# A change to a kernel

A Trainium2 kernel in raw Bass for eight cores. Each change is traced through the code before it is run; then its result is given, and at the end why.

## The inputs

From the reference program:

~~~python
kernel_name = 'mk_seq_preln_d1_jaxref_1024_be196f'
def setup_inputs(seed: int = 0):
    np.random.seed(seed)
    _w = jnp.asarray
    def _L0_attn_setup():
        import jax, jax.numpy as jnp
        import numpy as np
        B, T, E = (2, 2048, 1024)
        H, DH = (16, 64)
        DKV = 256
        DR = 32
        def _rope(x):
            d = x.shape[-1]
            t = x.shape[-2]
            half = d // 2
            inv = 1.0 / 10000.0 ** (jnp.arange(half, dtype=jnp.float32) / half)
            ang = jnp.arange(t, dtype=jnp.float32)[:, None] * inv[None, :]
            cos, sin = (jnp.cos(ang), jnp.sin(ang))
            x1, x2 = (x[..., :half], x[..., half:])
            return jnp.concatenate([x1 * cos - x2 * sin, x2 * cos + x1 * sin], axis=-1)
        key = jax.random.key(seed)
        ks = jax.random.split(key, 9)
        s = 0.02
        return {'x': jax.random.normal(ks[0], (B, T, E), dtype=jnp.float32), 'Wq': jax.random.normal(ks[1], (E, H * DH), dtype=jnp.float32) * s, 'Wqr': jax.random.normal(ks[2], (E, H * DR), dtype=jnp.float32) * s, 'Wkr': jax.random.normal(ks[3], (E, DR), dtype=jnp.float32) * s, 'Wkvd': jax.random.normal(ks[4], (E, DKV), dtype=jnp.float32) * s, 'Wku': jax.random.normal(ks[5], (DKV, H * DH), dtype=jnp.float32) * s, 'Wvu': jax.random.normal(ks[6], (DKV, H * DH), dtype=jnp.float32) * s, 'Wo': jax.random.normal(ks[7], (E, E), dtype=jnp.float32) * s, 'lobo_log': jnp.zeros((H,), dtype=jnp.float32)}
    _L0_attn_in = _L0_attn_setup()
    def _L0_ffn_setup():
        import jax, jax.numpy as jnp
        import numpy as np
        HIDDEN = 1024
        INNER = 4096
        def _weight_quant(w):
            scale = 1.0 / jnp.clip(jnp.mean(jnp.abs(w)), 1e-05)
            wq = jnp.clip(jnp.round(w * scale), -1.0, 1.0) / scale
            return w + jax.lax.stop_gradient(wq - w)
        def _act_quant(x):
            scale = 127.0 / jnp.clip(jnp.max(jnp.abs(x), axis=-1, keepdims=True), 1e-05)
            xq = jnp.clip(jnp.round(x * scale), -128.0, 127.0) / scale
            return x + jax.lax.stop_gradient(xq - x)
        def _bitlinear(x, w):
            return jnp.einsum('bsi,oi->bso', _act_quant(x), _weight_quant(w))
        key = jax.random.key(seed)
        k0, k1, k2, k3 = jax.random.split(key, 4)
        x = jax.random.normal(k0, (4, 2048, HIDDEN), dtype=jnp.float32)
        w_gate = jax.random.normal(k1, (INNER, HIDDEN), dtype=jnp.float32) / np.sqrt(HIDDEN)
        w_up = jax.random.normal(k2, (INNER, HIDDEN), dtype=jnp.float32) / np.sqrt(HIDDEN)
        w_down = jax.random.normal(k3, (HIDDEN, INNER), dtype=jnp.float32) / np.sqrt(INNER)
        return {'x': x, 'w_gate': w_gate, 'w_up': w_up, 'w_down': w_down}
    _L0_ffn_in = _L0_ffn_setup()
    _d = {
        "L0_attn_x": _L0_attn_in["x"],
        "L0_attn_Wq": _L0_attn_in["Wq"],
        "L0_attn_Wqr": _L0_attn_in["Wqr"],
        "L0_attn_Wkr": _L0_attn_in["Wkr"],
        "L0_attn_Wkvd": _L0_attn_in["Wkvd"],
        "L0_attn_Wku": _L0_attn_in["Wku"],
        "L0_attn_Wvu": _L0_attn_in["Wvu"],
        "L0_attn_Wo": _L0_attn_in["Wo"],
        "L0_attn_lobo_log": _L0_attn_in["lobo_log"],
        "L0_ffn_w_gate": _L0_ffn_in["w_gate"],
        "L0_ffn_w_up": _L0_ffn_in["w_up"],
        "L0_ffn_w_down": _L0_ffn_in["w_down"],
    }
    _x0 = _d["L0_attn_x"]
    _d["L0_attn_x"] = jax.random.normal(jax.random.fold_in(jax.random.key(seed), 1), (16, 2048, 1024), dtype=_x0.dtype)
    del _x0
    return _d
~~~

## The kernel

This version passes the check below. Parts that the changes do not touch are left out, as marked.

~~~python
import math
from contextlib import ExitStack
import numpy as np
import ml_dtypes
import concourse.bass as bass
import concourse.mybir as mybir
from concourse.bass_utils import run_bass_kernel_spmd
F32 = mybir.dt.float32
BF16 = mybir.dt.bfloat16
FP8 = mybir.dt.float8e4
U32 = mybir.dt.uint32
AF = mybir.ActivationFunctionType
ALU = mybir.AluOpType
AX = mybir.AxisListType
NCORE = 8
SEQ = 2
T = 2048
E = 1024
H, DH, DR, DKV = 16, 64, 32, 256
INNER = 4096
NST = 16
NTILE = SEQ * NST
NPAIR = H // 2
SCALE = 1.0 / math.sqrt(DH + DR)
EPS = 1e-5
NEG = -1.0e30
MAGIC = 1.5 * 2.0 ** 23
def host_constants():
# ... lines 29 to 42 left out
    c["c_tabk"] = np.concatenate(
        [np.tile(cos, (4, 1)), np.tile(sin, (4, 1))],
        axis=1).astype(np.float32)
    return c
def build_program():
# ... lines 48 to 51 left out
    def din(name, shape, dtype):
        d[name] = nc.dram_tensor(name, shape, dtype, kind="ExternalInput").ap()
    def dscr(name, shape, dtype):
        return nc.dram_tensor(name, shape, dtype, kind="Internal").ap()
# ... lines 56 to 71 left out
    out_d = nc.dram_tensor("out", [SEQ, T, E], F32, kind="ExternalOutput").ap()
# ... lines 73 to 75 left out
    def sb(name, shape, dtype, scope=ctx):
        return scope.enter_context(nc.sbuf_tensor(name, shape, dtype))
    def pst(name, shape, dtype, scope=ctx):
        return scope.enter_context(nc.psum_tensor(name, shape, dtype))
    def sem(name):
        return ctx.enter_context(nc.semaphore(name))
    def sems(name, n):
        return [sem("%s%d" % (name, b)) for b in range(n)]
    def need(eng, s, n):
        if n > 0:
            eng.wait_ge(s, n)
    class Own:
        def __init__(self, name):
            self.s = sem(name)
            self.n = 0
        def count(self, inst):
            self.n += 1
            return inst.then_inc(self.s, 1)
        def settle(self, eng):
            if self.n:
                eng.wait_ge(self.s, self.n)
# ... lines 97 to 111 left out
        def _(sync):
            for name, buf in (("c_ident", c_ident), ("c_mask", c_mask),
                              ("c_onesf", c_onesf), ("lobo4", lb4)):
                sync.dma_start(out=buf[:], in_=d[name]).then_inc(const_in, 16)
            sync.wait_ge(const_in, 16 * 4)
        @blk.scalar
        def _(scalar):
            scalar.wait_ge(const_in, 16 * 4)
            scalar.activation(out=c4[:], in_=lb4[:],
                              func=AF.Exp).then_inc(lobo_exp, 1)
        @blk.vector
        def _(vector):
            vown.count(vector.memset(epsc[:], EPS))
    att = ExitStack()
    hT = sb("hT", [128, 8 * T], BF16, att)
    V = sb("V", [128, NST * E], BF16, att)
# ... lines 128 to 134 left out
    QT = [[sb("QT%d%d" % (b, h), [128, T], BF16, att) for h in range(2)]
          for b in range(2)]
    KT = [[sb("KT%d%d" % (b, h), [128, T], BF16, att) for h in range(2)]
          for b in range(2)]
    tabq = sb("tabq", [128, T], F32, att)
    S = pst("S", [128, 4096], F32, att)
# ... lines 141 to 156 left out
    def q_matmuls(tensor, ps, P, hd, c):
        for k in range(8):
            a = 256 * k + 128 * hd
            mm = tensor.matmul(
                out=ps[:, 0:512], lhsT=wqb[P % 2][:, a:a + 128],
                rhs=hT[:, T * k + 512 * c:T * k + 512 * (c + 1)],
                start=(k == 0), stop=(k == 7))
        return mm
    def k_matmuls(tensor, ps, p, hd, c):
        for k in range(2):
            a = E * k + 64 * (2 * p + hd)
            mm = tensor.matmul(
                out=ps[0:64, 0:512], lhsT=wku[:, a:a + 64],
                rhs=latT[:, T * k + 512 * c:T * k + 512 * (c + 1)],
                start=(k == 0), stop=(k == 1))
        return mm
    def q_evict(vector, ps, P, hd, c):
        vector.tensor_tensor(QT[P % 2][hd][:, 512 * c:512 * (c + 1)],
                             ps[:, 0:512], tabq[:, 512 * c:512 * (c + 1)],
                             ALU.mult).then_inc(q_ev, 1)
    def k_evict(scalar, ps, P, hd, c):
        scalar.copy(out=KT[P % 2][hd][0:64, 512 * c:512 * (c + 1)],
                    in_=ps[0:64, 0:512]).then_inc(k_ev, 1)
    def load_wq(sync, P):
        p = P % NPAIR
        sync.dma_start(
            out=wq32[:].rearrange("p (k n) -> p k n", k=8),
            in_=d["wqp"].rearrange("(k p) n -> p k n", p=128)[
                :, :, 256 * p:256 * (p + 1)]).then_inc(wq_in, 16)
    def stage_prologue(s):
        sc = ExitStack()
        xb = [sb("xb%d_%d" % (s, b), [128, E], F32, sc) for b in range(3)]
        hb = [sb("hb%d_%d" % (s, b), [128, E], BF16, sc) for b in range(2)]
        tabk = sb("tabk%d" % s, [128, 2 * T], F32, sc)
        kra = sb("kra%d" % s, [128, 512], F32, sc)
# ... lines 192 to 202 left out
        with nc.Block() as blk:
            @blk.sync
            def _(sync):
                def load_x(i):
                    sync.dma_start(
                        out=xb[i % 3][:],
                        in_=d["x"][s, 128 * i:128 * i + 128, :]).then_inc(
                            a_x_in[i % 3], 16)
# ... lines 211 to 227 left out
                for i in range(NST):
                    I = NST * s + i
# ... lines 230 to 236 left out
                    if i == 4:
                        sync.wait_ge(wq_bf, P0 + 1)
                        load_wq(sync, P0 + 1)
                    if s == 0 and 6 <= i < 14:
                        k = i - 6
                        need(sync, a_wo, k - 1)
                        sync.dma_start(
                            out=wo32[k % 2][:],
                            in_=d["wo"][128 * k:128 * k + 128, :]).then_inc(
                                a_wo_in[k % 2], 16)
                    if s == 0 and 8 <= i:
                        k = i - 8
                        sync.wait_ge(a_wo, k + 1)
# ... lines 250 to 276 left out
            def _(vector):
                def stats(i):
                    I = NST * s + i
                    vector.wait_ge(a_x_in[i % 3],
                                   16 * ((6 if i % 3 == 0 else 5) * s
                                         + i // 3 + 1))
                    for f in range(2):
# ... lines 284 to 292 left out
                def hidden(i):
                    I = NST * s + i
                    vector.wait_ge(a_std, I + 1)
                    vown.count(vector.reciprocal(rs[:, i:i + 1],
                                                 sd[:, i:i + 1]))
                    vown.settle(vector)
                    need(vector, a_hT[i % 2], 16 * (I // 2))
                    vector.tensor_scalar(
                        out=hb[i % 2][:], in0=xb[i % 3][:],
                        scalar1=mv[:, 2 * i:2 * i + 1],
                        scalar2=rs[:, i:i + 1], op0=ALU.subtract,
                        op1=ALU.mult).then_inc(a_h, 1)
                def rope(c):
                    g = 4 * s + c
                    if c == 0:
                        vector.wait_ge(a_w_in[5], 16 * (s + 1))
                    vector.wait_ge(a_kr_ps, g + 1)
                    vown.count(vector.tensor_tensor(
                        kra[64:128, :], S[64:128, 1024:1536],
                        tabk[64:128, 512 * c:512 * (c + 1)], ALU.mult))
                    vector.tensor_tensor(
                        krb[64:128, :], S[64:128, 1536:2048],
                        tabk[64:128, T + 512 * c:T + 512 * (c + 1)],
                        ALU.mult).then_inc(a_kr, 1)
                    vown.settle(vector)
                    vector.wait_ge(a_kr, g + 1)
                    vector.tensor_tensor(
                        KT[0][0][64:128, 512 * c:512 * (c + 1)],
                        kra[64:128, :], krb[64:128, :],
                        ALU.add).then_inc(a_krd, 1)
                    vector.wait_ge(a_krd, g + 1)
                    for b, h in ((0, 1), (1, 0), (1, 1)):
                        vown.count(vector.tensor_copy(
                            out=KT[b][h][64:128, 512 * c:512 * (c + 1)],
                            in_=KT[0][0][64:128, 512 * c:512 * (c + 1)]))
                stats(0)
                for i in range(1, NST):
                    stats(i)
                    hidden(i - 1)
                    if i in (8, 12):
                        rope(i // 4 - 2)
                hidden(NST - 1)
                for c in (2, 3):
                    rope(c)
                if s == 0:
                    vector.wait_ge(a_tab, 16)
                for m in range(8):
                    c, hd = divmod(m, 2)
                    vector.wait_ge(q_ps, 8 * P0 + m + 1)
                    q_evict(vector, S[:, 3584:4096], P0, hd, c)
                if s == 1:
                    vector.wait_ge(w_sum, 1)
                    vown.count(vector.tensor_scalar(
                        out=mw[:, 0:3], in0=S[:, 0:3],
                        scalar1=1.0 / (INNER * E), scalar2=EPS, op0=ALU.mult,
                        op1=ALU.max))
                    vown.settle(vector)
                    vector.reciprocal(sw[:, 0:3], mw[:, 0:3]).then_inc(
                        w_mean, 1)
            @blk.scalar
            def _(scalar):
                def roots(c):
                    for i in range(4 * c, 4 * c + 4):
                        scalar.wait_ge(a_st, NST * s + i + 1)
                        scalar.activation(
                            out=sd[:, i:i + 1], in_=mv[:, 2 * i + 1:2 * i + 2],
                            func=AF.Sqrt, bias=epsc[:, 0:1]).then_inc(
                                a_std, 1)
                def evict(c):
                    g = 4 * s + c
                    scalar.wait_ge(a_lat_ps, g + 1)
                    scalar.copy(
                        out=latT3[:, :, 512 * c:512 * (c + 1)],
                        in_=S[:, 0:1024].rearrange("p (k t) -> p k t", k=2)
                    ).then_inc(a_lat, 1)
                    for i in range(4 * c, 4 * c + 4):
                        scalar.wait_ge(a_v_ps, NST * s + i + 1)
                        scalar.copy(out=V[:, E * i:E * (i + 1)],
                                    in_=S[:, 2048:3072]).then_inc(a_v, 1)
                if s == 0:
                    scalar.wait_ge(vown.s, 1)
                roots(0)
                roots(1)
                evict(0)
                roots(2)
                evict(1)
                roots(3)
                evict(2)
                evict(3)
                for m in range(8):
                    c, hd = divmod(m, 2)
                    scalar.wait_ge(k_ps, 8 * P0 + m + 1)
                    k_evict(scalar, S[:, 3072:3584], P0, hd, c)
            @blk.tensor
            def _(tensor):
                for c in range(4):
                    g = 4 * s + c
                    for b in range(2):
                        tensor.wait_ge(a_hT[b], 16 * (8 * s + 2 * c + 2))
                    if s == 0 and c == 0:
                        tensor.wait_ge(a_w, 4)
                    need(tensor, a_lat, g)
                    for m in range(2):
                        for k in range(8):
                            mm = tensor.matmul(
                                out=S[:, 512 * m:512 * (m + 1)],
                                lhsT=wkvd[:, DKV * k + 128 * m:
                                          DKV * k + 128 * (m + 1)],
                                rhs=hT[:, T * k + 512 * c:
                                       T * k + 512 * (c + 1)],
                                start=(k == 0), stop=(k == 7))
                    mm.then_inc(a_lat_ps, 1)
                    need(tensor, a_kr, g)
                    for m in range(2):
                        for k in range(8):
                            mm = tensor.matmul(
                                out=S[64:128, 1024 + 512 * m:
                                      1536 + 512 * m],
                                lhsT=wkr2[:, 128 * k + 64 * m:
                                          128 * k + 64 * (m + 1)],
                                rhs=hT[:, T * k + 512 * c:
                                       T * k + 512 * (c + 1)],
                                start=(k == 0), stop=(k == 7))
                    mm.then_inc(a_kr_ps, 1)
                    tensor.wait_ge(a_lat, g + 1)
                    for i in range(4 * c, 4 * c + 4):
                        need(tensor, a_v, NST * s + i)
                        for k in range(2):
                            for n in range(2):
                                mm = tensor.matmul(
                                    out=S[:, 2048 + 512 * n:
                                          2048 + 512 * (n + 1)],
                                    lhsT=latT[:, T * k + 128 * i:
                                              T * k + 128 * i + 128],
                                    rhs=wvu[:, E * k + 512 * n:
                                            E * k + 512 * (n + 1)],
                                    start=(k == 0), stop=(k == 1))
                        mm.then_inc(a_v_ps, 1)
                tensor.wait_ge(wq_bf, P0 + 1)
                for m in range(8):
                    c, hd = divmod(m, 2)
                    need(tensor, k_ev, 8 * P0 + m)
                    k_matmuls(tensor, S[:, 3072:3584], 0, hd,
                              c).then_inc(k_ps, 1)
                    need(tensor, q_ev, 8 * P0 + m)
                    q_matmuls(tensor, S[:, 3584:4096], P0, hd, c).then_inc(
                        q_ps, 1)
                if s == 1:
                    tensor.wait_ge(w_row, 3)
                    tensor.matmul(out=S[:, 0:3], lhsT=c_onesf[:],
                                  rhs=prow[:, 0:3], start=True,
                                  stop=True).then_inc(w_sum, 1)
        sc.close()
    NG = 64
    class Unit:
        pass
    units, kq_slot, pv_slot = [], {}, {}
    ring = 0
    npiece = 0
    for Gg in range(SEQ * (NG + 2)):
        sq, Gl = divmod(Gg, NG + 2)
        if Gl == 0:
            hold = [(), (), (), ()]
        for n4 in range(4):
            if Gl < NG:
                u = Unit()
                u.P = NPAIR * sq + Gl // 8
                u.n = 4 * (Gl % 8) + n4
                u.hd, u.r = n4 // 2, 1 - n4 % 2
                u.i = 15 - Gl % 8 if u.r else Gl % 8
                u.ki = 128 * (u.i + 1)
                u.pieces = []
                for col in range(0, u.ki, 1024):
                    npiece += 1
                    u.pieces.append((ring, col, min(1024, u.ki - col),
                                     hold[ring], npiece))
                    hold[ring] = (("exp", npiece),)
                    ring = (ring + 1) % 4
                u.last = npiece
                units.append(u)
            if n4 == 1 and Gl >= 2:
                g = NG * sq + Gl - 2
                pv_slot[g] = (ring, hold[ring])
                hold[ring] = (("at", g + 1),)
                ring = (ring + 1) % 4
            if n4 == 3 and Gl < NG - 8:
                m = 8 * (NPAIR * sq + Gl // 8 + 1) + Gl % 8
                kq_slot[m] = (ring, hold[ring])
                hold[ring] = (("q", m + 1), ("k", m + 1))
                ring = (ring + 1) % 4
    s_ps, s_nm, s_exp = sem("scores_ps"), sem("s_negmax"), sem("s_exp")
    p_T = sems("p_transposed", 4)
    pv_ps = sem("pv_ps")
    d_sum, d_rec, d_hl = sem("den_sum"), sem("den_rec"), sem("den_hilo")
    r_ps, r_sb = sem("r_ps"), sem("r_sb")
    at_sb, at_out = sem("at_sb"), sems("at_out", 2)
    w_in, w_pos, w_abs = sems("w_abs_in", 4), sem("w_pos"), sem("w_abs")
    t_in, t_c, t_q, t_out = (sems("t_in", 4), sem("t_c"), sem("t_q"),
                             sems("t_out", 3))
    released = {"exp": s_exp, "q": q_ev, "k": k_ev, "at": at_sb}
    def weight_piece(c):
        wi, a = divmod(c, 32)
        w = d[("wgT", "wuT", "wdT")[wi]]
        k, off = divmod(1024 * a, w.shape[1])
        return w.rearrange("(k p) n -> p k n", p=128)[:, k, off:off + 1024]
    def pieces_of(Gl):
        a = 3 * (Gl // 2) + Gl % 2
        return range(a, a + 1 + Gl % 2) if 0 <= Gl < NG else range(0)
    def stage_attention(s):
        sc = ExitStack()
        Pb = [sb("P%d_%d" % (s, b), [128, 1024 if b % 2 else T], BF16, sc)
              for b in range(4)]
        PT = [[sb("PT%d_%d%d" % (s, b, h), [128, 24 * 128], BF16, sc)
               for h in range(2)] for b in range(2)]
        nm = sb("nm%d" % s, [128, 8], F32, sc)
        nmt = sb("nmt%d" % s, [128, 4], F32, sc)
        den = [sb("den%d_%d" % (s, b), [128, 6], F32, sc) for b in range(2)]
        dsum = [sb("dsum%d_%d" % (s, b), [128, 4], F32, sc) for b in range(2)]
        rec = [sb("rec%d_%d" % (s, b), [128, 4], F32, sc) for b in range(2)]
        hi = [sb("hi%d_%d" % (s, b), [128, 256], BF16, sc) for b in range(2)]
        lo = [sb("lo%d_%d" % (s, b), [128, 256], BF16, sc) for b in range(2)]
        Rs = sb("Rs%d" % s, [128, 256], F32, sc)
        atb = [sb("atb%d_%d" % (s, b), [128, 256], BF16, sc) for b in range(2)]
        wr = [sb("wr%d_%d" % (s, b), [128, 1024], F32, sc) for b in range(4)]
        if s == 0:
            acc = sb("wacc", [128, 1024], F32, sc)
        else:
            w8 = [sb("w8o%d" % b, [128, 1024], FP8, sc) for b in range(3)]
        def unit(Gl, n4):
            return units[32 * NPAIR * s + 4 * Gl + n4]
        with nc.Block() as blk:
            @blk.sync
            def _(sync):
                def load_weights(Gl):
                    for c in pieces_of(Gl):
                        if s == 0:
                            need(sync, w_abs, c - 3)
                        else:
                            need(sync, t_q, c - 3)
                        sync.dma_start(
                            out=wr[c % 4][:], in_=weight_piece(c)).then_inc(
                                (w_in if s == 0 else t_in)[c % 4], 16)
                load_weights(0)
                for Gl in range(NG + 2):
                    Gg = NG * s + Gl
                    for n4 in range(4):
                        if Gl < NG:
                            u = unit(Gl, n4)
                            sync.wait_ge(s_exp, u.last)
                            if n4 == 0:
                                need(sync, pv_ps, Gg - 1)
                            o = 1024 * u.r
                            sync.dma_start_transpose(
                                out=PT[Gl % 2][u.hd][:, o:o + u.ki].rearrange(
                                    "p (j q) -> p j q", q=128),
                                in_=Pb[n4][:, 0:u.ki]).then_inc(p_T[n4], 16)
                        if n4 == 0 and Gl % 8 == 1 and Gl < NG - 16:
                            P = NPAIR * s + Gl // 8 + 2
                            sync.wait_ge(wq_bf, P)
                            load_wq(sync, P)
                        if n4 == 2 and Gl >= 2:
                            p, g = divmod(Gl - 2, 8)
                            sync.wait_ge(at_sb, Gg - 1)
                            sync.dma_start(
                                out=attnT_scr[s, p].rearrange(
                                    "p (i q) -> p i q", q=128)[
                                        :, g:16 - g:15 - 2 * g, :],
                                in_=atb[Gl % 2][:].rearrange(
                                    "p (r q) -> p r q", r=2)).then_inc(
                                        at_out[Gl % 2], 16)
                        if n4 == 2:
                            load_weights(Gl + 1)
                        if s == 1 and n4 == 3:
                            for c in pieces_of(Gl - 1):
                                wi, a = divmod(c, 32)
                                sync.wait_ge(t_q, c + 1)
                                sync.dma_start(
                                    out=w8_scr[wi, :, 1024 * a:
                                               1024 * (a + 1)],
                                    in_=w8[c % 3][:]).then_inc(
                                        t_out[c % 3], 16)
                for b in range(2):
                    sync.wait_ge(at_out[b], 16 * (NG // 2) * (s + 1))
                if s == 1:
                    for b in range(3):
                        sync.wait_ge(t_out[b], 16 * 32)
            @blk.tensor
            def _(tensor):
                def hold_for(waits):
                    for name, n in waits:
                        tensor.wait_ge(released[name], n)
                def scores(u):
                    q = QT[u.P % 2][u.hd]
                    kt = KT[u.P % 2][u.hd]
                    for slot, col, w, waits, k in u.pieces:
                        hold_for(waits)
                        o = 1024 * slot
                        for b in range(0, w, 512):
                            ww = min(512, w - b)
                            end = col + b + ww == u.ki
                            mm = tensor.matmul(
                                out=S[:, o + b:o + b + ww],
                                lhsT=q[:, 128 * u.i:128 * u.i + 128],
                                rhs=kt[:, col + b:col + b + ww],
                                start=True, stop=not end)
                        if end:
                            mm = tensor.matmul(
                                out=S[:, o + w - 128:o + w], lhsT=c_ident[:],
                                rhs=c_mask[:], start=False, stop=True)
                        mm.then_inc(s_ps, 1)
                def pv(Gl, o):
                    p, g = divmod(Gl, 8)
                    for j in range(16 - g):
                        for hd in range(2):
                            a = E * j + 64 * (2 * p + hd)
                            pt = PT[Gl % 2][hd]
                            if j <= g:
                                mm = tensor.matmul(
                                    out=S[64 * hd:64 * hd + 64,
                                          o:o + 256].rearrange(
                                              "p (r q) -> p r q", q=128),
                                    lhsT=V[:, a:a + 64],
                                    rhs=pt[:, 0:2048].rearrange(
                                        "p (r j q) -> p r j q", r=2,
                                        q=128)[:, :, j, :],
                                    start=(j == 0), stop=False)
                            else:
                                mm = tensor.matmul(
                                    out=S[64 * hd:64 * hd + 64,
                                          o + 128:o + 256],
                                    lhsT=V[:, a:a + 64],
                                    rhs=pt[:, 1024 + 128 * j:
                                           1152 + 128 * j],
                                    start=False, stop=(j == 15 - g))
                    mm.then_inc(pv_ps, 1)
                def reciprocals(Gl, o):
                    for r in range(2):
                        for part, src in enumerate((hi, lo)):
                            mm = tensor.matmul(
                                out=S[:, o + 128 * r:o + 128 * r + 128],
                                lhsT=src[Gl % 2][:, 128 * r:128 * r + 128],
                                rhs=c_ident[:], start=(part == 0),
                                stop=(part == 1))
                    mm.then_inc(r_ps, 1)
                for Gl in range(NG + 2):
                    Gg = NG * s + Gl
                    for n4 in range(4):
                        if Gl < NG:
                            u = unit(Gl, n4)
                            if u.n == 0:
                                tensor.wait_ge(q_ev, 8 * (u.P + 1))
                                tensor.wait_ge(k_ev, 8 * (u.P + 1))
                            scores(u)
                        if n4 == 1 and Gl >= 2:
                            slot, waits = pv_slot[Gg - 2]
                            hold_for(waits)
                            tensor.wait_ge(d_hl, Gg - 1)
                            reciprocals(Gl - 2, 1024 * slot + 512)
                            for b in range(4):
                                tensor.wait_ge(p_T[b], 16 * (Gg - 1))
                            pv(Gl - 2, 1024 * slot)
                        if n4 == 3 and Gl < NG - 8:
                            P = NPAIR * s + Gl // 8 + 1
                            m = 8 * P + Gl % 8
                            c, hd = divmod(Gl % 8, 2)
                            slot, waits = kq_slot[m]
                            tensor.wait_ge(wq_bf, P + 1)
                            hold_for(waits)
                            o = 1024 * slot
                            k_matmuls(tensor, S[:, o:o + 512], P % NPAIR, hd,
                                      c).then_inc(k_ps, 1)
                            q_matmuls(tensor, S[:, o + 512:o + 1024], P, hd,
                                      c).then_inc(q_ps, 1)
            @blk.vector
            def _(vector):
                def maximum(u):
                    U = 32 * u.P + u.n
                    col = nm[:, U % 8:U % 8 + 1]
                    if len(u.pieces) == 1:
                        o = 1024 * u.pieces[0][0]
                        vector.wait_ge(s_ps, u.last)
                        vector.tensor_reduce(
                            out=col, in_=S[:, o:o + u.ki], axis=AX.X,
                            op=ALU.max, negate=True).then_inc(s_nm, 1)
                        return
                    h = 2 * u.hd
                    need(vector, s_nm, U - 1)
                    for x, (slot, c0, w, waits, k) in enumerate(u.pieces):
                        o = 1024 * slot
                        vector.wait_ge(s_ps, k)
                        vown.count(vector.tensor_reduce(
                            out=nmt[:, h + x:h + x + 1], in_=S[:, o:o + w],
                            axis=AX.X, op=ALU.max, negate=True))
                    vown.settle(vector)
                    vector.tensor_tensor(col, nmt[:, h:h + 1],
                                         nmt[:, h + 1:h + 2],
                                         ALU.min).then_inc(s_nm, 1)
                def magnitude(c):
                    w = wr[c % 4][:].bitcast(U32)
                    vector.wait_ge(w_in[c % 4], 16 * (c // 4 + 1))
                    vector.tensor_scalar(
                        out=w, in0=w, scalar1=0x7fffffff, scalar2=None,
                        op0=ALU.bitwise_and).then_inc(w_pos, 1)
                def ternary(c):
                    vector.wait_ge(t_c, c + 1)
                    need(vector, t_out[c % 3], 16 * (c // 3))
                    vector.tensor_scalar(
                        out=w8[c % 3][:], in0=wr[c % 4][:], scalar1=-1.0,
                        scalar2=None, op0=ALU.max,
                        saturate=False).then_inc(t_q, 1)
                for Gl in range(NG + 2):
                    Gg = NG * s + Gl
                    for n4 in range(4):
                        if Gl < NG:
                            maximum(unit(Gl, n4))
                        if n4 == 1 and Gl >= 2:
                            b = Gl % 2
                            o = 1024 * pv_slot[Gg - 2][0]
                            vector.wait_ge(r_sb, Gg - 1)
                            vector.wait_ge(pv_ps, Gg - 1)
                            need(vector, at_out[b], 16 * ((Gg - 2) // 2))
                            vector.tensor_tensor(
                                atb[b][:], S[:, o:o + 256], Rs[:],
                                ALU.mult).then_inc(at_sb, 1)
                        if n4 == 1 and 1 <= Gl <= NG:
                            b = (Gl - 1) % 2
                            vector.wait_ge(d_sum, Gg)
                            vector.reciprocal(rec[b][:],
                                              dsum[b][:]).then_inc(d_rec, 1)
                        if n4 % 2 == 1:
                            x = n4 // 2
                            if s == 0:
                                for c in pieces_of(Gl)[x:x + 1]:
                                    magnitude(c)
                            else:
                                for c in pieces_of(Gl - 1)[x:x + 1]:
                                    ternary(c)
                        if s == 0 and n4 == 3 and Gl in (22, 43, 64):
                            wi = Gl // 21 - 1
                            vector.wait_ge(w_abs, 32 * (wi + 1))
                            vector.tensor_reduce(
                                out=prow[:, wi:wi + 1], in_=acc[:], axis=AX.X,
                                op=ALU.add).then_inc(w_row, 1)
                        if n4 == 3 and Gl < NG - 8:
                            P = NPAIR * s + Gl // 8 + 1
                            m = 8 * P + Gl % 8
                            c, hd = divmod(Gl % 8, 2)
                            o = 1024 * kq_slot[m][0] + 512
                            vector.wait_ge(q_ps, m + 1)
                            q_evict(vector, S[:, o:o + 512], P, hd, c)
            @blk.scalar
            def _(scalar):
                if s == 0:
                    scalar.wait_ge(lobo_exp, 1)
                for Gl in range(NG + 2):
                    Gg = NG * s + Gl
                    for n4 in range(4):
                        if n4 == 0 and Gl >= 2:
                            o = 1024 * pv_slot[Gg - 2][0] + 512
                            scalar.wait_ge(r_ps, Gg - 1)
                            need(scalar, at_sb, Gg - 2)
                            scalar.copy(out=Rs[:],
                                        in_=S[:, o:o + 256]).then_inc(r_sb, 1)
                        if Gl < NG:
                            u = unit(Gl, n4)
                            U = 32 * u.P + u.n
                            scalar.wait_ge(s_nm, U + 1)
                            need(scalar, p_T[n4], 16 * (U // 4))
                            for x, (slot, c0, w, waits, k) in enumerate(
                                    u.pieces):
                                a = 4 + u.hd if x else 2 * u.r + u.hd
                                scalar.activation(
                                    out=Pb[n4][:, c0:c0 + w],
                                    in_=S[:, 1024 * slot:1024 * slot + w],
                                    func=AF.Exp,
                                    bias=nm[:, U % 8:U % 8 + 1],
                                    accum_out=den[Gl % 2][:, a:a + 1]
                                ).then_inc(s_exp, 1)
                        if n4 == 3 and Gl < NG - 8:
                            P = NPAIR * s + Gl // 8 + 1
                            m = 8 * P + Gl % 8
                            c, hd = divmod(Gl % 8, 2)
                            o = 1024 * kq_slot[m][0]
                            scalar.wait_ge(k_ps, m + 1)
                            k_evict(scalar, S[:, o:o + 512], P, hd, c)
            @blk.gpsimd
            def _(gpsimd):
                if s == 1:
                    gpsimd.wait_ge(w_mean, 1)
                def sum_of_magnitudes(c):
                    wi, a = divmod(c, 32)
                    w = wr[c % 4]
                    gpsimd.wait_ge(w_pos, c + 1)
                    if a == 0:
                        need(gpsimd, w_row, wi)
                        gpsimd.tensor_copy(out=acc[:],
                                           in_=w[:]).then_inc(w_abs, 1)
                        return
                    gpsimd.wait_ge(w_abs, c)
                    gpsimd.tensor_tensor(acc[:], acc[:], w[:],
                                         ALU.add).then_inc(w_abs, 1)
                def rounded(c):
                    wi = c // 32
                    w = wr[c % 4]
                    gpsimd.wait_ge(t_in[c % 4], 16 * (c // 4 + 1))
                    gown.count(gpsimd.tensor_scalar(
                        out=w[:], in0=w[:], scalar1=sw[:, wi:wi + 1],
                        scalar2=MAGIC, op0=ALU.mult, op1=ALU.add))
                    gown.settle(gpsimd)
                    gpsimd.tensor_scalar(
                        out=w[:], in0=w[:], scalar1=MAGIC, scalar2=1.0,
                        op0=ALU.subtract, op1=ALU.min).then_inc(t_c, 1)
                for Gl in range(NG + 1):
                    Gg = NG * s + Gl
                    b = (Gl - 1) % 2
                    if Gl >= 1:
                        p = (Gl - 1) // 8
                        gpsimd.wait_ge(s_exp, unit(Gl - 1, 3).last)
                        need(gpsimd, d_rec, Gg - 2)
                        gown.count(gpsimd.tensor_tensor(
                            dsum[b][:], den[b][:, 0:4],
                            c4[:, 4 * p:4 * p + 4], ALU.add))
                        gown.settle(gpsimd)
                        gpsimd.tensor_tensor(
                            dsum[b][:, 2:4], dsum[b][:, 2:4], den[b][:, 4:6],
                            ALU.add).then_inc(d_sum, 1)
                    if Gl % 8 == 2 and Gl < NG - 16:
                        P = NPAIR * s + Gl // 8 + 2
                        gpsimd.wait_ge(wq_in, 16 * (P + 1))
                        need(gpsimd, q_ps, 8 * (P - 1))
                        gpsimd.tensor_copy(out=wqb[P % 2][:],
                                           in_=wq32[:]).then_inc(wq_bf, 1)
                    if s == 0:
                        for c in pieces_of(Gl - 1):
                            sum_of_magnitudes(c)
                    else:
                        for c in pieces_of(Gl):
                            rounded(c)
                    if Gl >= 1:
                        gpsimd.wait_ge(d_rec, Gg)
                        need(gpsimd, r_ps, Gg - 2)
                        rb = rec[b][:].unsqueeze(2).to_broadcast([128, 4, 64])
                        h3 = hi[b][:].rearrange("p (u c) -> p u c", u=4)
                        l3 = lo[b][:].rearrange("p (u c) -> p u c", u=4)
                        gown.count(gpsimd.tensor_copy(out=h3, in_=rb))
                        gown.settle(gpsimd)
                        gpsimd.tensor_tensor(l3, rb, h3,
                                             ALU.subtract).then_inc(d_hl, 1)
        sc.close()
    for s in range(SEQ):
        stage_prologue(s)
        stage_attention(s)
    att.close()
    ffn = ExitStack()
    f_w_in, f_wo_in = sems("f_w_in", 12), sem("f_wo_in")
    f_at_in, f_x_in = sems("f_at_in", 2), sems("f_x_in", 2)
    f_o_ps, f_x2, f_h2 = sem("f_o_ps"), sem("f_x2"), sem("f_h2")
    f_xq, f_xqT = sem("f_xq"), sems("f_xqT", 2)
    f_g_ps, f_u_ps, f_d_ps = sem("f_g_ps"), sem("f_u_ps"), sem("f_d_ps")
    f_gate, f_gup, f_q, f_gT = (sem("f_gate"), sem("f_gup"), sem("f_gupq"),
                                sem("f_gT"))
    f_o, f_out = sem("f_o"), sems("f_out", 2)
    f_var, f_std = sem("f_var"), sem("f_std")
    w8g = sb("w8g", [128, 8 * INNER], FP8, ffn)
    w8u = sb("w8u", [128, 8 * INNER], FP8, ffn)
    w8d = sb("w8d", [128, 32 * E], FP8, ffn)
    wosb = sb("wosb", [128, 8 * E], BF16, ffn)
    aT = [sb("aT%d" % b, [128, E], BF16, ffn) for b in range(2)]
    xb = [sb("fx%d" % b, [128, E], F32, ffn) for b in range(2)]
    x2 = [sb("x2_%d" % b, [128, E], F32, ffn) for b in range(3)]
    h2 = sb("h2", [128, E], F32, ffn)
    xq = sb("xq", [128, E], BF16, ffn)
    xqT = [sb("xqT%d" % b, [128, E], BF16, ffn) for b in range(2)]
    gates = [sb("gates%d" % b, [128, 1024], F32, ffn) for b in range(2)]
    gup = sb("gup", [128, INNER], F32, ffn)
    gupq = sb("gupq", [128, INNER], BF16, ffn)
    gqT = sb("gqT", [128, INNER], BF16, ffn)
    osb = [sb("osb%d" % b, [128, E], F32, ffn) for b in range(2)]
    fst = sb("fst", [128, 16], F32, ffn)
    fmv = sb("fmv", [128, 16], F32, ffn)
    mx = sb("mx", [128, 16], F32, ffn)
    fg = sb("fg", [128, NTILE], F32, ffn)
    fu = sb("fu", [128, NTILE], F32, ffn)
    fd = sb("fd", [128, NTILE], F32, ffn)
    psG = pst("psG", [128, 1024], F32, ffn)
    psU = pst("psU", [128, 1024], F32, ffn)
    psD = pst("psD", [128, 1024], F32, ffn)
    psO = pst("psO", [128, 1024], F32, ffn)
    with nc.Block() as blk:
        @blk.sync
        def _(sync):
            def load_tile(t):
                s, i = divmod(t, NST)
                need(sync, f_o_ps, t - 1)
                sync.dma_start(
                    out=aT[t % 2][:].rearrange("p (k t) -> p k t", k=8),
                    in_=attnT_scr[s, :, :, 128 * i:128 * i + 128].rearrange(
                        "k p t -> p k t")).then_inc(f_at_in[t % 2], 16)
                need(sync, f_x2, t - 1)
                sync.dma_start(out=xb[t % 2][:],
                               in_=d["x"][s, 128 * i:128 * i + 128, :]
                               ).then_inc(f_x_in[t % 2], 16)
            def transpose_xq(t):
                sync.wait_ge(f_xq, t + 1)
                need(sync, f_u_ps, 4 * (t - 1))
                sync.dma_start_transpose(
                    out=xqT[t % 2][:].rearrange("p (k t) -> p k t", k=8),
                    in_=xq[:]).then_inc(f_xqT[t % 2], 16)
            def store(t):
                s, i = divmod(t, NST)
                sync.wait_ge(f_o, t + 1)
                sync.dma_start(out=out_d[s, 128 * i:128 * i + 128, :],
                               in_=osb[t % 2][:]).then_inc(f_out[t % 2], 16)
# ... lines 906 to 943 left out
        def _(tensor):
            def project(t):
                tensor.wait_ge(f_at_in[t % 2], 16 * (t // 2 + 1))
                need(tensor, f_x2, t)
                for k in range(8):
                    for n in range(2):
                        mm = tensor.matmul(
                            out=psO[:, 512 * n:512 * (n + 1)],
                            lhsT=aT[t % 2][:, 128 * k:128 * k + 128],
                            rhs=wosb[:, E * k + 512 * n:E * k + 512 * (n + 1)],
                            start=(k == 0), stop=(k == 7))
                mm.then_inc(f_o_ps, 1)
            tensor.wait_ge(f_wo_in, 16)
            project(0)
            for t in range(NTILE + 1):
                if t < NTILE:
                    tensor.wait_ge(f_xqT[t % 2], 16 * (t // 2 + 1))
                    for Q in range(4):
                        u = 4 * t + Q
                        for x, ps, wsb, free, done in (
# ... lines 964 to 977 left out
                            mm.then_inc(done, 1)
                        if Q == 1 and t + 1 < NTILE:
                            project(t + 1)
                if t > 0:
# ... lines 982 to 996 left out
        def _(scalar):
            def root(t):
                scalar.wait_ge(f_var, t + 1)
                scalar.activation(out=fmv[:, 3:4], in_=fmv[:, 1:2],
                                  func=AF.Sqrt, bias=epsc[:, 0:1]).then_inc(
                                      f_std, 1)
            root(0)
            for t in range(NTILE):
                for Q in range(4):
                    if Q == 2 and t + 1 < NTILE:
                        root(t + 1)
                    u = 4 * t + Q
# ... lines 1009 to 1062 left out
            def product(t, Q):
                u = 4 * t + Q
                q4 = slice(1024 * Q, 1024 * (Q + 1))
                vector.wait_ge(f_gate, u + 1)
                vector.wait_ge(f_u_ps, u + 1)
                vown.settle(vector)
                vector.tensor_tensor(gup[:, q4], psU[:], gates[u % 2][:],
                                     ALU.mult).then_inc(f_gup, 1)
                vector.wait_ge(f_gup, u + 1)
                vown.count(vector.tensor_reduce(
                    out=mx[:, Q:Q + 1], in_=gup[:, q4], axis=AX.X,
                    op=ALU.max, apply_absolute_value=True))
# ... lines 1075 to 1102 left out
            def output(t):
                vector.wait_ge(f_d_ps, t + 1)
                need(vector, f_out[t % 2], 16 * (t // 2))
                vown.settle(vector)
                vector.scalar_tensor_tensor(
                    out=osb[t % 2][:], in0=psD[:], scalar=fd[:, t:t + 1],
                    in1=x2[t % 3][:], op0=ALU.mult, op1=ALU.add).then_inc(
                        f_o, 1)
# ... lines 1111 to 1125 left out
def make_inputs(full_inputs, core):
# ... lines 1127 to 1138 left out
    m = {
# ... lines 1140 to 1147 left out
        "lobo4": np.ascontiguousarray(np.broadcast_to(
            np.tile(lobo, (1, 2, 1)).reshape(1, 32), (128, 32))),
# ... lines 1150 to 1155 left out
def kernel(**inputs):
    nc, _ = build_program()
    in_maps = [make_inputs(inputs, c) for c in range(NCORE)]
    res = run_bass_kernel_spmd(nc, in_maps, core_ids=list(range(NCORE)))
    out = np.concatenate([np.asarray(r["out"]) for r in res.results], axis=0)
    return out.astype(np.float32)
~~~

## The check

Each version is built for the chip and then run in the instruction-level simulator with its race detector on. The run must end, and the outputs must be finite and agree with the reference within bounds. A version can fail by a data race, a semaphore race, a deadlock, NaN or inf, wrong values, a read of memory that it has not written, or a refusal by the build. The simulator fills memory that was never written with NaN and refuses most reads of bytes that still belong to an earlier tile.

## Change 1, to the kernel above

~~~diff
--- before.py
+++ after.py
@@ -458,7 +458,7 @@
                 u = Unit()
                 u.P = NPAIR * sq + Gl // 8
                 u.n = 4 * (Gl % 8) + n4
-                u.hd, u.r = n4 // 2, 1 - n4 % 2
+                u.hd, u.r = n4 % 2, 1 - n4 // 2
                 u.i = 15 - Gl % 8 if u.r else Gl % 8
                 u.ki = 128 * (u.i + 1)
                 u.pieces = []
@@ -500,7 +500,7 @@
         return range(a, a + 1 + Gl % 2) if 0 <= Gl < NG else range(0)
     def stage_attention(s):
         sc = ExitStack()
-        Pb = [sb("P%d_%d" % (s, b), [128, 1024 if b % 2 else T], BF16, sc)
+        Pb = [sb("P%d_%d" % (s, b), [128, T if b < 2 else 1024], BF16, sc)
               for b in range(4)]
         PT = [[sb("PT%d_%d%d" % (s, b, h), [128, 24 * 128], BF16, sc)
                for h in range(2)] for b in range(2)]
@@ -539,7 +539,7 @@
                         if Gl < NG:
                             u = unit(Gl, n4)
                             sync.wait_ge(s_exp, u.last)
-                            if n4 == 0:
+                            if n4 < 2:
                                 need(sync, pv_ps, Gg - 1)
                             o = 1024 * u.r
                             sync.dma_start_transpose(
~~~

### Trace

1. The hunks in order.
 - Hunk 1 changes `u.hd, u.r`. n4 = 0,1,2,3 was (hd,r) = (0,1),(0,0),(1,1),(1,0) and becomes (0,1),(1,1),(0,0),(1,0). It touches `u.i`, `u.ki`, `u.pieces`, and with them `ring`, `hold`, `pv_slot`, `kq_slot`.
 - Hunk 2 makes `Pb[0]`, `Pb[1]` T wide and `Pb[2]`, `Pb[3]` 1024 wide.
 - Hunk 3 makes sync meet the `pv_ps` wait at n4 = 0 and n4 = 1.

2. Do the `Pb` widths fit? For r = 1, `u.i = 15 - Gl % 8` lies in 8..15, so ki is 1152..2048, and those units are n4 = 0 and 1. For r = 0, ki is 128..1024, at n4 = 2 and 3. Two wide and two narrow buffers existed before, so the byte total is unchanged. Closed by `T if b < 2 else 1024`.

3. Is `PT` protected? `PT[Gl % 2][hd]` is written first by n4 = 0 for hd 0 and by n4 = 1 for hd 1. `need(sync, pv_ps, Gg - 1)` precedes both on sync, and the second wait merely repeats a value already reached. Offset `1024 * u.r` with ki ≤ 1024 for r = 0 stays below the r = 1 region, which ends at 3072 = 24*128.

4. Do `nmt` and `den` keep distinct columns? Two-piece units are now adjacent, U and U+1, using `h` = 0 and 2, so columns 0,1 and 2,3. Column reuse comes at U+4, and `need(vector, s_nm, U - 1)` then covers the earlier reader. `den` columns follow from `u.r` and `u.hd`: 2,3 and 4,5 for r = 1, 0,1 for r = 0. The gpsimd sum wants exactly that, and waits for `unit(Gl - 1, 3).last`.

5. Ring by hand, s = 0. Each r = 1 unit takes two slots, each r = 0 unit one.
 - Gl=0: n4=0 slots 0,1 (pieces 1,2); n4=1 slots 2,3 (pieces 3,4); n4=2 slot 0 (piece 5, holds exp 1); n4=3 slot 1 (piece 6, holds exp 2); `kq_slot[8]` = slot 2, holds exp 3. ring = 3.
 - Gl=1: pieces 7,8 in slots 3,0 (exp 4, exp 5); pieces 9,10 in slots 1,2 (exp 6; q 9 and k 9); piece 11 slot 3 (exp 7); piece 12 slot 0 (exp 8); `kq_slot[9]` = slot 1 (exp 9). ring = 2.
 - Gl=2: pieces 13,14 in slots 2,3 (exp 10, exp 11); pieces 15,16 in slots 0,1 (exp 12; q 10 and k 10). ring is 2 again, so `pv_slot[0]` = slot 2 with hold `("exp", 13)`.

6. Do Gl = 0 and 1 run? Scalar has no `r_ps` wait for Gl < 2. Its exps need only `s_nm` and `p_T`, whose producers have what they need; `k_evict` and `q_evict` for m = 8 fall at Gl = 0, n4 = 3, ahead of piece 10. gpsimd reaches `d_sum`, and vector answers with `d_rec` at Gl = 1. So `s_exp` can reach 12.

7. Can exp 13 happen before the tensor engine needs it? On tensor at Gl = 2, n4 = 1, after `scores(u)`: `slot, waits = pv_slot[Gg - 2]`, `hold_for(waits)`, meaning `s_exp >= 13`, and only then `reciprocals(...)`, whose last matmul does `then_inc(r_ps, 1)`. On scalar at Gl = 2, n4 = 0, the first act is `scalar.wait_ge(r_ps, Gg - 1)`, r_ps >= 1, placed before the `activation` loop for that unit. Piece 13 is that unit's first piece.

8. The cycle: scalar waits for r_ps 1; r_ps 1 comes from reciprocals(0); tensor holds that for s_exp 13; s_exp 13 comes from the scalar instruction behind its wait. Only `scores`-consuming scalar activations increment `s_exp`, and only `reciprocals` increments `r_ps`. No other engine can break it. The engines' streams are in program order, so neither gets past its wait.

9. Why the old order escaped: n4 = 0 and 1 then used three slots, so the PV piece took the fourth slot, whose earlier holder belonged to work before this group's exps. Four slots now go first and the ring wraps onto the group's own first piece. With all r = 1 units two pieces long, this repeats at every Gl from 2 to 63, not only here.

10. Anything met earlier? The prologue is unaltered. In groups 0 and 1 the slot holds of step 5 keep each PSUM slot behind its last reader, and step 4 covers the small columns. No race precedes Gl = 2.

11. Weighing: the widths, columns and `PT` waits are consistent, but the four-slot ring now puts PV behind an exp that itself waits for the reciprocals. The stall is certain on every schedule and arrives at Gl = 2 of the first sequence, so a deadlock is the expected failure.

Verdict before the run: it deadlocks (chance of passing: 2 in 100).

### Result

The version deadlocked.

~~~text
DeadlockException: Deadlock detected!
simulate(): machine quiescent with 5 timeline(s) still parked — deadlock:
  Core 0: ACT waits for PE, PE waits for ACT.
  Core 0: ACT is stuck at I-7968 (EventSemaphore, just before kernel.py:754): r_ps (Sem153) is 0 and must be >= 1. PE I-1916 (Matmult, kernel.py:631) would add 1, but comes 5 instructions after I-1911, where PE is stuck; 127 more instructions would add to it.
  Core 0: PE is stuck at I-1911 (EventSemaphore, just before kernel.py:631): s_exp (Sem144) is 12 and must be >= 13. ACT I-7972 (Activation, kernel.py:764) would add 1, but comes 4 instructions after I-7968, where ACT is stuck; 755 more instructions would add to it.
  Core 0: SP is stuck at I-887 (EventSemaphore, just before kernel.py:545): s_exp (Sem144) is 12 and must be >= 14. ACT I-7972 (Activation, kernel.py:764) would add 1, but comes 4 instructions after I-7968, where ACT is stuck; 755 more instructions would add to it.
  Core 0: DVE is stuck at I-6155 (EventSemaphore, just before kernel.py:714): r_sb (Sem154) is 0 and must be >= 1. ACT I-7969 (TensorCopy, kernel.py:754) would add 1, but comes 1 instruction after I-7968, where ACT is stuck; 127 more instructions would add to it.
  Core 0: PL is stuck at I-9160 (EventSemaphore, just before kernel.py:837): den_rec (Sem151) is 1 and must be >= 2. DVE I-6159 (Reciprocal, kernel.py:720) would add 1, but comes 4 instructions after I-6155, where DVE is stuck; 126 more instructions would add to it.
~~~

## Trying a fix

Steps 7 and 8 found this fault: ACT parked on `r_ps` 0 of 1 and PE on `s_exp` 12 of 13 are their two waits; SP, DVE and PL queue behind. The repair must let the exps of unit n4 = 0 precede the wait for `r_ps`.

~~~diff
--- before.py
+++ after.py
@@ -748,5 +748,5 @@
                     Gg = NG * s + Gl
                     for n4 in range(4):
-                        if n4 == 0 and Gl >= 2:
+                        if n4 == 1 and Gl >= 2:
                             o = 1024 * pv_slot[Gg - 2][0] + 512
                             scalar.wait_ge(r_ps, Gg - 1)
~~~

The PV slot always wraps onto the group's first piece, whose exp now comes before the copy to `Rs`, so the cycle opens in every group. The risk is `den[Gl % 2]`: those exps no longer follow the `r_ps` wait. They still follow `s_nm`, which vector raises after its `d_sum` wait in group Gl - 1, so gpsimd's reads are past. `Rs` keeps its `at_sb` wait, and no buffer or count changes. A hidden second fault looks unlikely. Chance of passing: 92 in 100.

The patched version passed the check.

The run confirms that both sequences end with correct outputs and no reported race; the patched version was not run on a chip. The patch cures the fault, and the regrouping stays. ACT can no longer copy to `Rs` before the exps of unit n4 = 0.

The forecast's "always" is too wide: the wrap holds for Gl 2 to 63, as Gl 64 and 65 have no pieces. "The repair must let the exps of unit n4 = 0 precede the wait" is too strict. By the code, taking the PV slot after unit n4 = 0, in the ring loop and on PE, would also open the cycle, with the copy to `Rs` left where it was; that is untested.

## Why change 1 failed

The rule comes from the code: a wait placed ahead of the instruction that the awaited producer itself depends on closes a cycle.

In the kernel at the top the first two units took three slots. At Gl 2 to 63 PV got the slot of the previous group's K/Q work, or of that group's last score piece, so no exp of its own group stood in its hold.

A chip would hang too: the wait is unsatisfiable on any schedule, and the Trainium skill's page on debugging hangs lists that as a usual cause.

The trace in hindsight. The verdict was right. Steps 5, 7 and 8 decided it, and they hold.

The counts agree with the message: 64 groups of 6 pieces over two sequences make 768 exps, so after 12 there remain 756, which are I-7972 and 755 more. The message also bears out step 6, that groups 0 and 1 run through. Step 9's claim that every Gl from 2 to 63 repeats the hold follows from the code, but neither run shows it: the failing one stopped at Gl = 2, and in the patched version the hold no longer blocks. The deciding steps rest on printed lines; step 6 also needs `wq_bf` to reach 2 for the K/Q work of Gl = 0, and the instruction that adds that count is among the lines left out.

To carry over. When a change reorders work that takes slots from a ring, recompute by hand which release each slot then waits for, and check that its producer does not stand, in its own engine's program order, behind a wait on the work that takes the slot.
